# A change to a kernel

A Trainium2 kernel in raw Bass. Each change is traced through the code before it is run; then its result is given, and at the end why.

## The inputs

From the reference program:

~~~python
kernel_name = 'mk_conv_seq_d2_conv_nhwc512_17ea09'
~~~

The reference program's inputs, by name, type and shape:

~~~text
x: float32 [8, 32, 32, 512]
L0_conv_gn_scale: float32 [512]
L0_conv_gn_bias: float32 [512]
L0_conv_w_qkv: float32 [512, 1536]
L0_conv_b_qkv: float32 [1536]
L0_conv_w_out: float32 [512, 512]
L0_conv_b_out: float32 [512]
L1_conv_ln_g: float32 [512]
L1_conv_ln_b: float32 [512]
L1_conv_wq: float32 [512, 512]
L1_conv_bq: float32 [512]
L1_conv_wv: float32 [512, 512]
L1_conv_bv: float32 [512]
L1_conv_dw_w: float32 [512, 1, 7, 7]
L1_conv_dw_b: float32 [512]
L1_conv_pw_w: float32 [2, 512, 1, 1]
L1_conv_mq_w: float32 [512, 512]
L1_conv_mq_b: float32 [512]
L1_conv_mk_w: float32 [512, 512]
L1_conv_mk_b: float32 [512]
L1_conv_mv_w: float32 [512, 512]
L1_conv_mv_b: float32 [512]
L1_conv_mo_w: float32 [512, 512]
L1_conv_mo_b: float32 [512]
L1_conv_mlp_w: float32 [512, 512]
L1_conv_mlp_b: float32 [512]
~~~

## The kernel

This version passes the check below. Parts that the changes do not touch are left out, as marked.

~~~python
from contextlib import ExitStack
import concourse.bass as bass
from concourse import mybir
F32 = mybir.dt.float32
F32R = mybir.dt.float32r
ACT = mybir.ActivationFunctionType
ALU = mybir.AluOpType
AX = mybir.AxisListType.X
P = 128
B = 8
TOK = 1024
C = 512
CT = C // P
# ... lines 14 to 17 left out
HW = 32
GRID = 16
NS = GRID * GRID
KS = 7
PADW = HW + KS - 1
SB_START = 16512
SB_END = 229344
class Region:
    def __init__(self, nc, start, end):
        self.nc, self.at, self.end = nc, start, end
    def take(self, name, shape, dt=F32):
        size = 4
        for n in shape[1:]:
            size *= n
        size = (size + 31) // 32 * 32
        assert self.at + size <= self.end, (name, self.at + size - self.end)
        t = self.nc.alloc_sbuf_tensor_at(name, shape, dt, offset=self.at)
        self.at += size
        return t
# ... lines 37 to 49 left out
def layer0(nc, x, gn_scale, gn_bias, w_qkv, b_qkv, w_out, b_out, x2, n_images=B):
    NB = TOK // 256
    U = NH * TT
    QSCALE = 1.0 / HD
    with ExitStack() as ctx:
        def sem(name):
            return ctx.enter_context(nc.semaphore("a_" + name))
        ps = ctx.enter_context(nc.psum_tensor("a_ps", [P, 8, 512], F32))
# ... lines 58 to 65 left out
        vec = R.take("a_vec", [P, 20])
# ... lines 67 to 87 left out
        S = Region(nc, split, SB_END)
# ... lines 89 to 112 left out
        xt_ps, xt_sb, bn_ok, bn_ag = sem("xt_ps"), sem("xt_sb"), sem("bn_ok"), sem("bn_ag")
        st_ok, st_ps, var_ok, rstd_ok = sem("st_ok"), sem("st_ps"), sem("var_ok"), sem("rstd_ok")
        chain = sem("chain")
        xn_ok, xh_ok, xl_ok = sem("xn_ok"), sem("xh_ok"), sem("xl_ok")
# ... lines 117 to 196 left out
        with nc.Block() as block:
            @block.sync
            def _(sp):
# ... lines 200 to 209 left out
            def _(pool):
# ... lines 211 to 224 left out
            def _(act):
# ... lines 226 to 236 left out
            def _(pe):
# ... lines 238 to 256 left out
            def _(dve):
# ... lines 258 to 286 left out
        def image(i, after=None):
            with nc.Block() as block:
                @block.sync
                def _(sp):
# ... lines 291 to 316 left out
                def _(pe):
# ... lines 318 to 428 left out
                def _(act):
                    def evict(g):
# ... lines 431 to 435 left out
                        elif m < CT:
                            act.activation(qk[:, m, s * HALF:(s + 1) * HALF], ps[:, g % 8, :], ACT.Identity,
                                           bias=bq[:, m:m + 1], scale=QSCALE).then_inc(qk_sb, 1)
                        else:
                            act.activation(qk[:, m, s * HALF:(s + 1) * HALF], ps[:, g % 8, :], ACT.Identity,
                                           bias=vec[:, 8 + m:9 + m]).then_inc(qk_sb, 1)
                    for g in range(len(groups) - LATE):
                        evict(g)
                    for i_ in range(U + 7):
# ... lines 445 to 456 left out
                        if 2 <= i_ < U + 2:
                            u = i_ - 2
                            b = u // 2
                            for g in range(2):
# ... lines 461 to 464 left out
                                act.activation(ph[:, b % 2, 4 * g:4 * g + 4, (u % 2) * P:(u % 2 + 1) * P],
                                               ps[:, 4 + n % 2, :].rearrange("p (k q) -> p k q", k=4),
                                               ACT.Copy).then_inc(ph_ok, 1)
                        if i_ < U:
# ... lines 469 to 471 left out
                            act.activation(prob[:, i_ % 2, :], ps[:, 2 * (i_ % 2):2 * (i_ % 2) + 2, :]
                                           .rearrange("p a b -> p (a b)"), ACT.Exp,
                                           bias=neg_max[:, i_:i_ + 1], accum_out=row_sum[:, i_:i_ + 1]).then_inc(exp_ok, 1)
                            if i_ < LATE:
                                evict(len(groups) - LATE + i_)
                        if i_ in SPLIT_AT:
                            c, n = SPLIT_AT[i_]
                            act.wait_ge(att_ok, 2 * NB * (c + 1) if c < CT - 1 else U // 2 - NB + (i_ - U) // 2 + 1)
                            act.activation(ah[c][:, n], qk[:, c, n], ACT.Copy).then_inc(ah_ok, 1)
                    if after is not None:
# ... lines 482 to 484 left out
                        for c in range(CT):
                            act.wait_ge(xn_ok, c + 1)
                            high(act, c).then_inc(xh_ok, 1)
                @block.vector
                def _(dve):
# ... lines 490 to 499 left out
                    for i_ in range(U + 7):
# ... lines 501 to 504 left out
                        if 6 <= i_ <= U + 4 and i_ % 2 == 0:
# ... lines 506 to 510 left out
                            dve.tensor_tensor(fold_s[own_half(h), b % 2, :], ps[own_half(h), 6 + b % 2, 0:256],
                                              fold_t[own_half(h), :], ALU.add).then_inc(fold_add, 1)
# ... lines 513 to 524 left out
                        if i_ in SPLIT_AT:
                            c, n = SPLIT_AT[i_]
                            dve.wait_ge(ah_ok, list(SPLIT_AT).index(i_) + 1)
                            dve.tensor_tensor(al[c][:, n], qk[:, c, n], raw(ah[c][:, n]), ALU.subtract)\
                               .then_inc(al_ok, 1)
                    def residual(t):
                        dve.wait_ge(out_ps, t + 1)
                        dve.wait_ge(res_ok, t + 1)
                        dve.tensor_tensor(tok[t], ps[:, 4 + t % 4, :], tok[t], ALU.add).then_inc(out_ok, 1)
                    def split(c):
                        dve.wait_ge(xh_ok, c + 1)
                        low(dve, c).then_inc(xl_ok, 1)
# ... lines 537 to 564 left out
                def _(pool):
                    def stage(h, parts):
                        j, n = h % 2, STAGE * h
                        hi = kh[:, j, :]
                        if 0 in parts:
                            pool.wait_ge(s_ld[j], 64 * (h // 2 + 1))
                            pool.tensor_scalar(hi, raw(qs[:, j, :]), 1.0, 0.0, ALU.mult, ALU.add).then_inc(staged, 1)
# ... lines 572 to 575 left out
                        if 1 in parts:
# ... lines 577 to 579 left out
                            pool.tensor_scalar(hi, raw(kl[:, j, :]), 1.0, 0.0, ALU.mult, ALU.add).then_inc(staged, 1)
# ... lines 581 to 586 left out
                    for b in range(U // 2):
# ... lines 588 to 590 left out
                        pool.tensor_tensor(qk[own_half(h), h // 2, (b % NB) * 256:(b % NB + 1) * 256],
                                           fold_s[own_half(h), b % 2, :], fold_r[own_half(h), b % 2, :],
                                           ALU.mult).then_inc(att_ok, 1)
# ... lines 594 to 597 left out
                    for t in range(TT):
                        pool.wait_ge(r_ld[t], 16)
                        pool.tensor_tensor(tok[t], tok[t], bout[:], ALU.add).then_inc(res_ok, 1)
                        if after is not None and t == POWER_AT:
                            pool.wait_ge(res_ok, t + 1)
                            pool.wait_ge(var_ok, 1)
                            pool.tensor_tensor(small[:, 32:36], small[:, 28:32], neg_half[:], ALU.pow)\
                                .then_inc(rstd_ok, 1)
                            pool.wait_ge(rstd_ok, 1)
# ... lines 607 to 611 left out
        first_nums = [s.num for s in (*wq_ld, wo_ld, wql_ok, ld, cst, spl, pe_s, chn)]
        assert max(first_nums) + 1 == min(nums) and len(first_nums) == min(nums) - min(first_nums)
        nc.all_engine_barrier(sems_to_clear=range(min(first_nums), max(nums) + 1))
def layer1(nc, x2, ln_g, ln_b, wq, bq, wv, bv, dw_w, dw_b, pw_w, mq_w, mq_b, mk_w, mk_b, mv_w, mv_b,
           mo_w, mo_b, mlp_w, mlp_b, out, n_images=B):
    NK = NS
    KT = NK // P
    QG = 4
    GR = TT // QG
# ... lines 621 to 636 stand in the diff
            return ctx.enter_context(nc.semaphore("b_" + name))
        ps = ctx.enter_context(nc.psum_tensor("b_ps", [P, 8, 512], F32))
        R = Region(nc, SB_START, SB_END)
        names = ("wq", "wqm", "wvk", "wvv", "mo", "mlp")
        wh = {n: R.take(f"b_{n}_hi", [P, CT, C], F32R) for n in names}
        wl = {n: R.take(f"b_{n}_lo", [P, CT, C], F32R) for n in names}
        ident = R.take("b_ident", [P, P])
# ... lines 644 to 648 left out
        refs = R.take("b_refs", [P, 2, NS])
        vec = R.take("b_vec", [P, 40])
        dww = R.take("b_dww", [P, CT, KS * KS])
# ... lines 652 to 670 left out
        q_at = R.at
        qh = R.take("b_qh", [P, CT, TOK], F32R)
        ql = R.take("b_ql", [P, CT, TOK], F32R)
        l_at = R.at
        xh, xl, ln = [], [], []
        for s in range(2):
            if s == 0:
                xh.append(R.take(f"b_xh{s}", [P, CT, C], F32R))
            ln.append(Region(nc, R.at, SB_END).take(f"b_ln{s}", [P, CT, C]))
            xl.append(R.take(f"b_xl{s}", [P, CT, C], F32R))
            if s == 1:
# ... lines 682 to 688 stand in the diff
        diag = E.take("b_diag", [P, DIAGS, P])
        E = Region(nc, t_at, SB_END)
        ith = E.take("b_it_hi", [P, KT, 2, NK], F32R)
        itl = E.take("b_it_lo", [P, KT, 2, NK], F32R)
        hat = E.take("b_hat", [P, TT, NS])
        E = Region(nc, t_at, SB_END)
        xy = E.take("b_xy", [P, 2, NS])
        hx = E.take("b_hx", [P, NS])
        E = Region(nc, x_at, q_at)
        kch = E.take("b_kc_hi", [P, CT, NK], F32R)
        kcl = E.take("b_kc_lo", [P, CT, NK], F32R)
        vh = E.take("b_v_hi", [P, KT, C], F32R)
        vl = E.take("b_v_lo", [P, KT, C], F32R)
        E = Region(nc, l_at, t_at)
        qs = E.take("b_qs", [P, SLOTS, TOK], F32R)
        kh = E.take("b_kh", [P, SLOTS, NK], F32R)
        kl = E.take("b_kl", [P, SLOTS, NK], F32R)
        prob = E.take("b_prob", [P, 2, QG, NK])
        E = Region(nc, t_at, SB_END)
        ph = E.take("b_ph", [P, 2, KT, 512], F32R)
        pl = E.take("b_pl", [P, 2, KT, 512], F32R)
        z = Region(nc, l_at + 16384, t_at).take("b_z", [P, TT, C])
        E = Region(nc, t_at, SB_END)
        zn = E.take("b_zn", [P, 2, C])
        zh = E.take("b_zh", [P, 2, CT, P], F32R)
        zl = E.take("b_zl", [P, 2, CT, P], F32R)
        ot = E.take("b_ot", [P, 2, C])
        W = Region(nc, q_at, SB_END)
# ... lines 717 to 719 left out
        rows = W.take("b_rows", [40, P])
        wide = W.take("b_wide", [P, 2, CT, P])
        bo_raw = W.take("b_bo_raw", [P, C])
        bm_raw = W.take("b_bm_raw", [P, C])
        assert W.at <= SB_END
        x_ld = [sem(f"x_ld{t}") for t in range(TT)]
# ... lines 726 to 737 stand in the diff
        nums = [s.num for s in [*x_ld, *z_ld, *s_ld, *o_st, *singles]]
        assert sorted(nums) == list(range(min(nums), max(nums) + 1))
        ld, cst, hi_ok, lo_ok, pe_s, chn = (sem("s_" + n) for n in ("ld", "cst", "hi", "lo", "pe", "chn"))
        wt_sb, mlp_hi = sem("s_wt"), sem("s_mlp_hi")
        mo_hi, w_ld = sem("s_mo_hi"), {n: sem("s_" + n) for n in raws}
        N_LD = 15
        def centre(dve, t):
            return dve.scalar_tensor_tensor(ln[t // 4][:, t % 4, :], xs[:, t, :], mv[:, t, 0:1], lng[:],
                                            ALU.subtract, ALU.mult)
        def scale(dve, t):
            here = ln[t // 4][:, t % 4, :]
            return dve.scalar_tensor_tensor(here, here, rstd[:, t:t + 1], lnb[:], ALU.mult, ALU.add)
        def high(act, t):
            return act.activation(xh[t // 4][:, t % 4, :], ln[t // 4][:, t % 4, :], ACT.Copy)
# ... lines 752 to 754 left out
        def three(pe, bank, left, right, first, last):
            (lh, ll), (rh, rl) = left, right
            for e, (a, b) in enumerate(((lh, rh), (lh, rl), (ll, rh))):
                mm = pe.matmul(bank, a, b, start=first and e == 0, stop=last and e == 2)
# ... lines 759 to 764 left out
        def prepared(dve, t, n):
            centre(dve, t).then_inc(ln1, 1)
            dve.wait_ge(ln1, n)
            scale(dve, t).then_inc(ln_ok, 1)
        with nc.Block() as block:
            @block.sync
            def _(sp):
# ... lines 772 to 779 left out
                sp.dma_start(dww[:], dw_w.rearrange("(t p) k -> p t k", p=P)).then_inc(ld, 16)
# ... lines 781 to 790 left out
            def _(pool):
# ... lines 792 to 807 left out
                for s in range(2):
                    here = slice(4 * s, 4 * s + 4)
                    pool.wait_ge(var_ok, s + 1)
                    pool.tensor_tensor(rstd[:, here], rstd[:, here], neg_half[:], ALU.pow).then_inc(rstd_ok, 1)
                    pool.wait_ge(rstd_ok, s + 1)
            products = (("wqm", wqt, "mq"), ("wvk", wvt, "mk"), ("wvv", wvt, "mv"))
            @block.scalar
            def _(act):
                act.wait_ge(w_ld["wq"], 16)
                act.activation(wh["wq"][:], raws["wq"][:], ACT.Copy).then_inc(hi_ok, 1)
                for t in range(4):
                    act.wait_ge(ln_ok, t + 1)
                    high(act, t).then_inc(xh_ok, 1)
                for g in range(12):
                    n, j = products[g // 4][0], g % 4
                    act.wait_ge(pe_s, 9 + g + 1)
                    act.activation(wh[n][:, j, :], ps[:, g % 8, :], ACT.Copy).then_inc(hi_ok, 1)
                    if g == 3:
                        act.wait_ge(w_ld["mo"], 16)
                        act.activation(wh["mo"][:], raws["mo"][:], ACT.Copy).then_inc(mo_hi, 1)
                        act.wait_ge(w_ld["mlp"], 16)
                        act.wait_ge(chn, 1)
                        for k in range(CT):
                            act.activation(wh["mlp"][:, k, :], raws["mlp"][:, k, :], ACT.Copy,
                                           scale=vec[:, 32 + k:33 + k]).then_inc(mlp_hi, 1)
                for t in range(4, TT):
                    act.wait_ge(ln_ok, t + 1)
                    high(act, t).then_inc(xh_ok, 1)
            @block.tensor
            def _(pe):
# ... lines 838 to 861 left out
                pe.wait_ge(xh_ok, 4)
                pe.wait_ge(xl_ok, 4)
                for c in range(CT):
                    for k in range(CT):
                        mm = project(pe, 0, c, k)
                    mm.then_inc(q_ps, 1)
# ... lines 868 to 883 left out
            def _(dve):
# ... lines 885 to 888 left out
                dve.tensor_copy(vec[:], ps[:, 0, 0:40]).then_inc(chn, 1)
                dve.wait_ge(hi_ok, 1)
                dve.tensor_tensor(wl["wq"][:], raws["wq"][:], raw(wh["wq"][:]), ALU.subtract).then_inc(wt_sb, 1)
                for s in range(2):
                    for t in range(4 * s, 4 * s + 4):
                        dve.wait_ge(x_ld[t], 16)
                        dve.bn_stats(bn[:, t, :], xs[:, t, :]).then_inc(bn_ok, 1)
                    for t in range(4 * s, 4 * s + 4):
                        dve.wait_ge(bn_ok, t + 1)
                        dve.bn_aggr(mv[:, t, :], bn[:, t, :]).then_inc(bn_ag, 1)
                    dve.wait_ge(bn_ag, 4 * s + 4)
                    dve.tensor_scalar(rstd[:, 4 * s:4 * s + 4], mv[:, 4 * s:4 * s + 4, 1], 1e-5, None, ALU.add)\
                       .then_inc(var_ok, 1)
                dve.wait_ge(wt_sb, 9)
                for t in range(4):
                    centre(dve, t).then_inc(ln1, 1)
                dve.wait_ge(rstd_ok, 1)
                for t in range(4):
                    dve.wait_ge(ln1, t + 1)
                    scale(dve, t).then_inc(ln_ok, 1)
                for t in range(4):
                    dve.wait_ge(xh_ok, t + 1)
                    low(dve, t).then_inc(xl_ok, 1)
                for g in range(12):
# ... lines 913 to 916 left out
                    if g == 3:
                        dve.wait_ge(mo_hi, 1)
                        dve.tensor_tensor(wl["mo"][:], raws["mo"][:], raw(wh["mo"][:]), ALU.subtract).then_inc(wt_sb, 1)
                        for k in range(CT):
                            dve.wait_ge(mlp_hi, k + 1)
                            dve.scalar_tensor_tensor(wl["mlp"][:, k, :], raws["mlp"][:, k, :], vec[:, 32 + k:33 + k],
                                                     raw(wh["mlp"][:, k, :]), ALU.mult, ALU.subtract).then_inc(wt_sb, 1)
                dve.wait_ge(cst, 13)
                dve.tensor_scalar(refs[:], refs[:], 0.5, 2.0 / GRID, ALU.add, ALU.mult).then_inc(chn, 1)
                dve.wait_ge(chn, 2)
                dve.tensor_scalar(refs[:], refs[:], -1.0, None, ALU.add).then_inc(chn, 1)
                dve.wait_ge(pe_s, 22)
                for g, (dst, at) in enumerate(((bqm, 8), (bkm, 12), (bvm, 16))):
                    dve.tensor_tensor(dst[:], ps[:, 5, 4 * g:4 * g + 4], vec[:, at:at + 4], ALU.add).then_inc(chn, 1)
                dve.wait_ge(chn, 6)
                dve.tensor_copy(wide[:, 0], bvm[:].unsqueeze(2).to_broadcast([P, CT, P])).then_inc(chn, 1)
                dve.tensor_copy(wide[:, 1], vec[:, 36:40].unsqueeze(2).to_broadcast([P, CT, P])).then_inc(chn, 1)
                dve.wait_ge(pe_s, 23)
                dve.tensor_tensor(bmo[:], ps[:, 2, :], bo_raw[:], ALU.add).then_inc(chn, 1)
                dve.tensor_tensor(bmlp[:], ps[:, 3, :], bm_raw[:], ALU.add).then_inc(chn, 1)
                dve.wait_ge(rstd_ok, 2)
                for t in range(4, TT):
                    prepared(dve, t, t + 1)
                for t in range(4, TT):
# ... lines 941 to 949 stand in the diff
        POWER_AT = (3, 5)
        LN_AT = {4: (0,), 5: (1,), 6: (2,), 7: (3, 4), 8: (5,), 9: (6,), 10: (7,)}
        LOW_AT = {5: (0,), 6: (1,), 7: (2,), 8: (3,), 9: (4,), 10: (5,), 11: (6, 7)}
        EACH = {s.num: 8 for s in (bn_ok, bn_ag, ln1, ln_ok, xh_ok, xl_ok, q_ps, q_sb, qh_ps, qh_sb, ql_sb, mo_ps,
                                   z1_ok, z_ok, zvar, zrstd, zn_ok, nb_ok, zt_ps, zh_ok, zl_ok, ml_ps, y_ok, ge_ok, out_ok)}
        EACH[zvar.num] = 2 * TT
        EACH.update({s.num: 4 for s in (pad_ok, gelu_ok, k_ps, k_sb, kl_sb)})
        EACH.update({s.num: 2 for s in (var_ok, rstd_ok, hx_ok, hat_ok, it_ps, ih_ok, il_ok, v_ps, vh_ok, vl_ok)})
        EACH.update({s.num: U for s in (score, max_ok, inv_ok, av_ps, ah_ok, al_ok)})
        EACH.update({s.num: KT * U for s in (tr_ps, ph_ok, pl_ok)})
        EACH.update({s.num: QG * U for s in (exp_ok, sc_ok)})
# ... lines 961 to 969 stand in the diff
            at = counted(r)
            more = r + 1 < n_images
            def q_copies(h):
                j = h % SLOTS
                sp.dma_start(raw(qs[0:HD, j, :]), raw(qh[own_half(h), h // 2, :])).then_inc(s_ld[j], 16)
                sp.dma_start(raw(qs[HD:P, j, :]), raw(ql[own_half(h), h // 2, :])).then_inc(s_ld[j], 16)
# ... lines 976 to 1014 left out
        def tensor_image(pe, r):
            at = counted(r)
            more = r + 1 < n_images
            def projection(s, c):
                for k in range(CT):
                    if c == 0:
                        pe.wait_ge(xh_ok, at(xh_ok, 8 * (1 - s) + 4 * s + k + 1))
                        pe.wait_ge(xl_ok, at(xl_ok, 8 * (1 - s) + 4 * s + k + 1))
                    mm = project(pe, s, c, k)
                mm.then_inc(q_ps, 1)
            for c in range(CT):
# ... lines 1026 to 1043 stand in the diff
                    s, m = g // CT, g % CT
                    n = slice(m * P, (m + 1) * P)
                    for k in range(CT):
# ... lines 1047 to 1054 stand in the diff
                        pe.wait_ge(gelu_ok, at(gelu_ok, k + 1))
                    mm = pe.matmul(ps[:, 7, c * NS:(c + 1) * NS],
                                   vec[:, 20 + 4 * c + k:21 + 4 * c + k].to_broadcast([P, P]), o[:, k, :],
                                   start=k == 0, stop=k == CT - 1)
            mm.then_inc(off_ps, 1)
            queries(range(3, 6))
            pe.wait_ge(tanh_ok, at(tanh_ok, 1))
            for st in range(KT):
                n = slice(st * P, (st + 1) * P)
                for t in range(TT):
                    pe.wait_ge(hat_ok, at(hat_ok, t // 4 + 1))
                    mm = pe.matmul(ps[:, IT_BANK[st], :], hat[:, t, n], xs[:, t, :], start=t == 0, stop=t == TT - 1)
                mm.then_inc(it_ps, 1)
            queries(range(6, 8))
            pe.wait_ge(ih_ok, at(ih_ok, KT))
            pe.wait_ge(il_ok, at(il_ok, KT))
            for m in range(CT):
# ... lines 1072 to 1074 left out
                for f in range(4):
                    e, st = f // 2, f % 2
                    mm = three(pe, ps[:, K_BANK[m], 0:NK], (wh["wvk"][:, f, n], wl["wvk"][:, f, n]),
# ... lines 1078 to 1104 left out
            def scores(u):
# ... lines 1106 to 1117 left out
                for t in range(QG):
                    dst = ps[:, 2 * (u % 2) + t // 2, (t % 2) * NK:(t % 2 + 1) * NK]
# ... lines 1120 to 1135 left out
            def mixed(t, chunks):
# ... lines 1137 to 1139 left out
                for k in chunks:
                    if t in (0, TT // 2) or k == 0:
                        done = 2 * GR * (k + 1) - (1 if t < TT // 2 else 0)
                        pe.wait_ge(ah_ok, at(ah_ok, done))
                        pe.wait_ge(al_ok, at(al_ok, done))
# ... lines 1145 to 1193 left out
        def scalar_image(act, r):
            at = counted(r)
            more = r + 1 < n_images
            def diagonal(e):
                c, n = pe_taps[e]
                act.activation(diag[:, e % DIAGS, :], ident[:], ACT.Copy, scale=dww[:, c, n:n + 1])\
                   .then_inc(dg_ok, 1)
            for e in range(DIAGS):
                if r > 0 and e == 0:
                    act.wait_ge(ml_ps, at(ml_ps, 0))
                if r > 0 and e == DIAGS // 2:
# ... lines 1205 to 1216 stand in the diff
                act.activation(qh[:, m, :].rearrange("p (c s) -> p s c", s=2)[:, s, :], ps[:, QH_BANK[g], :],
                               ACT.Identity, bias=bqm[:, m:m + 1]).then_inc(qh_sb, 1)
            act.wait_ge(tap, at(tap, len(taps)))
            query(0)
            act.wait_ge(off_ps, at(off_ps, 1))
            act.activation(xy[:].rearrange("p k n -> p (k n)"), ps[:, 7, :], ACT.Tanh).then_inc(tanh_ok, 1)
            query(1)
            act.wait_ge(xy_ok, at(xy_ok, 3))
            act.activation(hx[:], xy[:, 1, :], ACT.Abs, bias=neg_x[:, 0:1]).then_inc(hx_ok, 1)
            for t in range(TT):
                act.activation(hat[:, t, :], xy[:, 0, :], ACT.Abs, bias=neg_y[:, t:t + 1]).then_inc(hy_ok, 1)
                if t == 0:
                    act.wait_ge(hx_ok, at(hx_ok, 1))
                    act.activation(hx[:], hx[:], ACT.Relu, bias=1.0, scale=-1.0).then_inc(hx_ok, 1)
                if t % 4 == 3:
                    half = hat[:, t - 3:t + 1, :]
                    act.wait_ge(hy_ok, at(hy_ok, t + 1 + t // 4))
                    act.activation(half, half, ACT.Relu, bias=1.0, scale=-1.0).then_inc(hy_ok, 1)
            for g in range(2, 6):
                query(g)
            for st in range(KT):
                act.wait_ge(it_ps, at(it_ps, st + 1))
                act.activation(ith[:, st, :, :], ps[:, IT_BANK[st], :].rearrange("p (r e) -> p e r", e=2),
                               ACT.Copy).then_inc(ih_ok, 1)
            for g in range(6, 8):
                query(g)
            for m in range(CT):
                act.wait_ge(k_ps, at(k_ps, m + 1))
                act.activation(kch[:, m, :], ps[:, K_BANK[m], 0:NK], ACT.Identity, bias=bkm[:, m:m + 1])\
                    .then_inc(k_sb, 1)
            def values(r):
                act.wait_ge(v_ps, at(v_ps, r + 1))
                act.activation(vh[:, r, :], ps[:, V_BANK[r], :], ACT.Copy).then_inc(vh_ok, 1)
            def output(u):
                h, g = u // GR, u % GR
                act.wait_ge(av_ps, at(av_ps, u + 1))
                act.activation(qh[own_half(h), h // 2, g * 512:(g + 1) * 512],
                               ps[own_half(h), 6 + u % 2, :], ACT.Copy).then_inc(ah_ok, 1)
            def transposes(u):
                for kt in range(KT):
# ... lines 1257 to 1260 left out
                    act.activation(ph[:, u % 2, kt, :], ps[:, 4 + kt, :], ACT.Copy).then_inc(ph_ok, 1)
            def exponents(u):
# ... lines 1263 to 1265 left out
                for t in range(QG):
                    c = QG * u + t
                    act.activation(prob[:, u % 2, t, :],
                                   ps[:, 2 * (u % 2) + t // 2, (t % 2) * NK:(t % 2 + 1) * NK], ACT.Exp,
                                   bias=neg_max[:, c:c + 1], accum_out=row_sum[:, c:c + 1]).then_inc(exp_ok, 1)
# ... lines 1271 to 1280 left out
            def next_high(w):
                act.wait_ge(ln_ok, at(ln_ok, 8 + w + 1))
                if w >= 4:
                    act.wait_ge(out_ok, at(out_ok, w + 1))
                high(act, w).then_inc(xh_ok, 1)
            for t in range(TT + 3):
                if 2 <= t < TT + 2:
# ... lines 1288 to 1291 left out
                    act.activation(zh[:, u % 2, :, :], ps[:, 2 + u % 2, :].rearrange("p (k q) -> p k q", k=CT),
                                   ACT.Copy).then_inc(zh_ok, 1)
                if t < TT:
                    act.wait_ge(zrstd, at(zrstd, t + 1))
                    act.activation(znb[:, t:t + 1], znm[:, t:t + 1], ACT.Copy, scale=zrs[:, t:t + 1])\
                       .then_inc(nb_ok, 1)
                    act.wait_ge(nb_ok, at(nb_ok, t + 1))
                    act.activation(zn[:, t % 2, :], z[:, t, :], ACT.Identity, bias=znb[:, t:t + 1],
                                   scale=zrs[:, t:t + 1]).then_inc(zn_ok, 1)
                if t >= 3:
                    u = t - 3
                    act.wait_ge(y_ok, at(y_ok, u + 1))
                    act.activation(ot[:, u % 2, :], ot[:, u % 2, :], ACT.Gelu).then_inc(ge_ok, 1)
# ... lines 1305 to 1307 left out
        def vector_image(dve, r):
            at = counted(r)
            more = r + 1 < n_images
            def link(ins):
                steps[0] += 1
                ins.then_inc(chain, 1)
                dve.wait_ge(chain, steps[0])
            done = 0
            def convolve(upto):
# ... lines 1317 to 1342 stand in the diff
                dve.wait_ge(q_ps, at(q_ps, g + 1))
                inside = qpad[:, c, :].rearrange("p (y x) -> p y x", x=PADW)[
                    :, KS // 2 + 16 * s:KS // 2 + 16 * s + 16, KS // 2:KS // 2 + HW]
                dve.tensor_tensor(inside, ps[:, Q_BANK[g], :].rearrange("p (y x) -> p y x", x=HW),
                                  bqw[:].rearrange("p (y x) -> p y x", x=HW), ALU.add).then_inc(q_sb, 1)
                if s == 1 and c < CT - 1:
                    convolve(SOLO * (c + 1) // (CT - 1))
            convolve(len(taps))
            def query(g):
# ... lines 1352 to 1354 left out
                dve.scalar_tensor_tensor(ql[here].rearrange("p (c s) -> p s c", s=2)[:, s, :],
                                         ps[:, QH_BANK[g], :], bqm[:, m:m + 1],
                                         raw(qh[here]).rearrange("p (c s) -> p s c", s=2)[:, s, :],
                                         ALU.add, ALU.subtract).then_inc(ql_sb, 1)
            query(0)
            dve.wait_ge(tanh_ok, at(tanh_ok, 1))
            dve.tensor_tensor(xy[:], xy[:], refs[:], ALU.add).then_inc(xy_ok, 1)
            dve.wait_ge(xy_ok, at(xy_ok, 1))
            dve.tensor_scalar(xy[:], xy[:], 1.0, HW / 2 / 2.0, ALU.add, ALU.mult).then_inc(xy_ok, 1)
            dve.wait_ge(xy_ok, at(xy_ok, 2))
            dve.tensor_scalar(xy[:], xy[:], 1.0, 0.5 * (HW - 1), ALU.add, ALU.mult).then_inc(xy_ok, 1)
# ... lines 1366 to 1380 left out
            for m in range(CT):
                dve.wait_ge(k_sb, at(k_sb, m + 1))
                dve.scalar_tensor_tensor(kcl[:, m, :], ps[:, K_BANK[m], 0:NK], bkm[:, m:m + 1],
                                         raw(kch[:, m, :]), ALU.add, ALU.subtract).then_inc(kl_sb, 1)
# ... lines 1385 to 1420 left out
            def next_low(w):
                dve.wait_ge(xh_ok, at(xh_ok, 8 + w + 1))
                low(dve, w).then_inc(xl_ok, 1)
            def next_ln(w):
                dve.wait_ge(rstd_ok, at(rstd_ok, 2 + w // 4 + 1))
# ... lines 1426 to 1428 left out
            for t in range(TT + 4):
                if t < TT:
                    dve.wait_ge(mo_ps, at(mo_ps, t + 1))
                    dve.wait_ge(z_ok, at(z_ok, t + 1))
                    dve.tensor_tensor(z[:, t, :], ps[:, MO_BANK[t % 3], :], z[:, t, :], ALU.add).then_inc(z1_ok, 1)
# ... lines 1434 to 1436 left out
                    dve.tensor_scalar(zrs[:, t:t + 1], zmv[:, t, 1:2], 1e-5, None, ALU.add).then_inc(zvar, 1)
                    dve.tensor_scalar(znm[:, t:t + 1], zmv[:, t, 0:1], -1.0, None, ALU.mult).then_inc(zvar, 1)
# ... lines 1439 to 1443 left out
                if more:
                    for w in STATS_AT.get(t, ()):
                        dve.wait_ge(x_ld[w], at(x_ld[w], 32))
                        dve.bn_stats(bn[:, w, :], xs[:, w, :]).then_inc(bn_ok, 1)
                        dve.wait_ge(bn_ok, at(bn_ok, 8 + w + 1))
                        dve.bn_aggr(mv[:, w, :], bn[:, w, :]).then_inc(bn_ag, 1)
                        if w % 4 == 3:
                            dve.wait_ge(bn_ag, at(bn_ag, 8 + w + 1))
                            dve.tensor_scalar(rstd[:, w - 3:w + 1], mv[:, w - 3:w + 1, 1], 1e-5, None, ALU.add)\
                               .then_inc(var_ok, 1)
# ... lines 1454 to 1457 left out
                if 3 <= t < TT + 3:
# ... lines 1459 to 1462 left out
                    dve.tensor_tensor(ot[:, u % 2, :], ps[:, 4 + u % 2, :], bmlp[:], ALU.add).then_inc(y_ok, 1)
        def gpsimd_image(pool, r):
            at = counted(r)
            more = r + 1 < n_images
            def pad(c, n):
                pool.memset(qpad[:, c, :], 0.0).then_inc(pad_ok, 1)
                pool.wait_ge(pad_ok, at(pad_ok, n))
# ... lines 1470 to 1475 stand in the diff
                pool.tensor_scalar(prob[:, u % 2, t, :], prob[:, u % 2, t, :], row_inv[:, c:c + 1], 0.0,
                                   ALU.mult, ALU.add).then_inc(sc_ok, 1)
                pool.wait_ge(sc_ok, at(sc_ok, c + 1))
            def residual(t):
                pool.wait_ge(z_ld[t], at(z_ld[t], 16))
                pool.tensor_tensor(z[:, t, :], z[:, t, :], bmo[:], ALU.add).then_inc(z_ok, 1)
# ... lines 1482 to 1484 left out
            for t in range(TT + 3):
# ... lines 1486 to 1492 left out
                if more and t in POWER_AT:
                    s = POWER_AT.index(t)
                    here = slice(4 * s, 4 * s + 4)
                    pool.wait_ge(var_ok, at(var_ok, 2 + s + 1))
                    pool.tensor_tensor(rstd[:, here], rstd[:, here], neg_half[:], ALU.pow).then_inc(rstd_ok, 1)
                    pool.wait_ge(rstd_ok, at(rstd_ok, 2 + s + 1))
                if t >= 3:
                    u = t - 3
                    pool.wait_ge(ge_ok, at(ge_ok, u + 1))
                    pool.tensor_tensor(ot[:, u % 2, :], ot[:, u % 2, :], z[:, u, :], ALU.add).then_inc(out_ok, 1)
# ... lines 1503 to 1510 left out
        with nc.Block() as block:
            @block.sync
            def _(sp):
# ... lines 1514 to 1516 left out
            def _(pe):
# ... lines 1518 to 1520 left out
            def _(act):
# ... lines 1522 to 1524 left out
            def _(dve):
# ... lines 1526 to 1528 left out
            def _(pool):
# ... lines 1530 to 1558 left out
~~~

## The check

Each version is built for the chip and then run in the instruction-level simulator with its race detector on. The run must end, and the outputs must be finite and agree with the reference within bounds. A version can fail by a data race, a semaphore race, a deadlock, NaN or inf, wrong values, a read of memory that it has not written, or a refusal by the build. The simulator fills memory that was never written with NaN and refuses most reads of bytes that still belong to an earlier tile.

## Change 1, to the kernel above

~~~diff
--- before.py
+++ after.py
@@ -621,16 +621,27 @@
     U = NH * GR
     SLOTS = 4
     DIAGS = 16
-    DVE_TAPS = [29, 29, 28, 28]
+    POOL_TAPS = [0, 16, 12, 16]
+    DVE_TAPS = [36, 21, 18, 15]
+    PRODUCTS = 8
     SOLO = 20
-    left = [[(c, n) for n in range(DVE_TAPS[c])] + [(c, None)] for c in range(CT)]
-    taps = [left[0].pop(0) for _ in range(SOLO)]
-    while any(left):
-        for l in [l for l in left if l][:4]:
-            taps.append(l.pop(0))
+    PE_SUM, POOL_SUM = -1, -2
+    SEEDED = (1, 2)
+    first_dve = POOL_TAPS
+    first_pe = [POOL_TAPS[c] + DVE_TAPS[c] for c in range(CT)]
+    taps = []
+    for c in range(CT):
+        taps += [(c, n) for n in range(first_dve[c], first_pe[c])] + [(c, PE_SUM)]
+    taps.append((CT - 1, POOL_SUM))
     tap_before = [max([m + 1 for m in range(k) if taps[m][0] == taps[k][0]], default=0) for k in range(len(taps))]
-    taps_upto = [taps.index((c, None)) + 1 for c in range(CT)]
-    pe_taps = [(c, n) for c in range(CT) for n in range(DVE_TAPS[c], KS * KS)]
+    taps_upto = [max(m + 1 for m in range(len(taps)) if taps[m][0] == c) for c in range(CT)]
+    pool_taps = [(c, n) for c in range(CT) for n in range(POOL_TAPS[c])]
+    from_act = [e % 2 == 1 for e in range(len(pool_taps))]
+    pool_ops = [1 if n == 0 or from_act[e] else 2 for e, (c, n) in enumerate(pool_taps)]
+    ops_upto = [sum(pool_ops[:e]) for e in range(len(pool_taps) + 1)]
+    pool_upto = [sum(o for o, e in zip(pool_ops, pool_taps) if e[0] <= c) for c in range(CT)]
+    act_taps = [e for e in range(len(pool_taps)) if from_act[e]]
+    pe_taps = [(c, n) for c in range(CT) for n in range(first_pe[c], KS * KS)]
     pe_upto = [sum(e[0] <= c for e in pe_taps) for c in range(CT)]
     with ExitStack() as ctx:
         def sem(name):
@@ -682,7 +693,10 @@
                 xh.append(R.take(f"b_xh{s}", [P, CT, C], F32R))
         t_at = R.at
         assert t_at + 16384 <= SB_END
-        qpad = Region(nc, q_at, l_at).take("b_qpad", [P, CT, PADW * PADW])
+        E = Region(nc, q_at, l_at)
+        qpad = E.take("b_qpad", [P, CT, PADW * PADW])
+        prod = E.take("b_prod", [P, PRODUCTS, NS])
+        own = E.take("b_own", [P, NS])
         E = Region(nc, t_at, SB_END)
         acc = E.take("b_acc", [P, CT, NS])
         o = E.take("b_o", [P, CT, NS])
@@ -726,12 +740,12 @@
         z_ld = [sem(f"z_ld{t}") for t in range(TT)]
         s_ld = [sem(f"s_ld{j}") for j in range(SLOTS)]
         o_st = [sem(f"o_st{j}") for j in range(2)]
-        (bn_ok, bn_ag, var_ok, rstd_ok, ln1, ln_ok, xh_ok, xl_ok, pad_ok, q_ps, q_sb, dg_ok, dg_used, tap,
+        (bn_ok, bn_ag, var_ok, rstd_ok, ln1, ln_ok, xh_ok, xl_ok, pad_ok, q_ps, q_sb, dg_ok, dg_used, tap, ptap, prod_ok,
          gelu_ok, qh_ps, qh_sb, ql_sb, off_ps, tanh_ok, xy_ok, hx_ok, hy_ok, hat_ok, it_ps, ih_ok, il_ok, k_ps, k_sb,
          kl_sb, v_ps, vh_ok, vl_ok, score, max_ok, exp_ok, inv_ok, sc_ok, tr_ps, ph_ok, pl_ok, av_ps, ah_ok, al_ok,
          mo_ps, z1_ok, z_ok, zvar, zrstd, zn_ok, nb_ok, zt_ps, zh_ok, zl_ok, ml_ps, y_ok, ge_ok, out_ok, chain) = singles = [
             sem(n) for n in (
-                "bn_ok bn_ag var_ok rstd_ok ln1 ln_ok xh_ok xl_ok pad_ok q_ps q_sb dg_ok dg_used tap "
+                "bn_ok bn_ag var_ok rstd_ok ln1 ln_ok xh_ok xl_ok pad_ok q_ps q_sb dg_ok dg_used tap ptap prod_ok "
                 "gelu_ok qh_ps qh_sb ql_sb off_ps tanh_ok xy_ok hx_ok hy_ok hat_ok it_ps ih_ok il_ok k_ps k_sb "
                 "kl_sb v_ps vh_ok vl_ok score max_ok exp_ok inv_ok sc_ok tr_ps ph_ok pl_ok av_ps ah_ok al_ok "
                 "mo_ps z1_ok z_ok zvar zrstd zn_ok nb_ok zt_ps zh_ok zl_ok ml_ps y_ok ge_ok out_ok chain").split()]
@@ -941,9 +955,10 @@
                     dve.wait_ge(xh_ok, t + 1)
                     low(dve, t).then_inc(xl_ok, 1)
         nc.all_engine_barrier()
-        QH_BANK = (4, 5, 6, 0, 1, 2, 4, 5)
-        IT_BANK = (7, 3)
-        K_BANK = (6, 3, 7, 2)
+        QUERY_BEHIND = (0, 2, 3)
+        QH_BANK = (4, 5, 0, 1, 2, 3, 4, 5)
+        IT_BANK = (7, 6)
+        K_BANK = (6, 7, 2, 3)
         V_BANK = (6, 7)
         MO_BANK = (0, 1, 6)
         STATS_AT = {1: (0,), 2: (1, 2), 3: (3,), 4: (4, 5), 5: (6, 7)}
@@ -961,9 +976,15 @@
         EACH.update({s.num: 16 for s in (*x_ld, *z_ld)})
         EACH.update({s.num: 192 for s in s_ld})
         EACH.update({s.num: 64 for s in o_st})
-        EACH.update({dg_ok.num: len(pe_taps), dg_used.num: len(pe_taps), tap.num: len(taps), off_ps.num: 1,
+        EACH.update({dg_ok.num: len(pe_taps), dg_used.num: len(pe_taps), tap.num: len(taps), ptap.num: sum(pool_ops), prod_ok.num: len(act_taps), off_ps.num: 1,
                      tanh_ok.num: 1, xy_ok.num: 3, hy_ok.num: TT + 2})
         steps = [0]
+        def window(c, n):
+            dy, dx = n // KS, n % KS
+            return qpad[:, c, :].rearrange("p (y x) -> p y x", x=PADW)[
+                :, dy:dy + 2 * GRID - 1:2, dx:dx + 2 * GRID - 1:2]
+        def grid(ap):
+            return ap.rearrange("p (y x) -> p y x", x=GRID)
         def counted(r):
             return lambda sem, n: r * EACH[sem.num] + n
         def sync_image(sp, r):
@@ -1026,18 +1047,12 @@
                 if r > 0 and c < 2:
                     pe.wait_ge(y_ok, at(y_ok, c - 1))
                 projection(1, c)
-            for e, (c, n) in enumerate(pe_taps):
-                first, last = n == DVE_TAPS[c], n == KS * KS - 1
-                if first:
-                    pe.wait_ge(q_sb, at(q_sb, CT + c + 1))
-                pe.wait_ge(dg_ok, at(dg_ok, e + 1))
-                dy, dx = n // KS, n % KS
-                src = qpad[:, c, :].rearrange("p (y x) -> p y x", x=PADW)[
-                    :, dy:dy + 2 * GRID - 1:2, dx:dx + 2 * GRID - 1:2]
-                mm = pe.matmul(ps[:, c, 0:NS], diag[:, e % DIAGS, :], src, start=first, stop=last)
-                mm.then_inc(dg_used, 1)
             def queries(groups):
                 for g in groups:
+                    if g < 2:
+                        pe.wait_ge(q_sb, at(q_sb, CT + g + 1))
+                    if g == 2:
+                        pe.wait_ge(tap, at(tap, taps_upto[0]))
                     if g >= 6:
                         pe.wait_ge(qh_sb, at(qh_sb, g - 5))
                         pe.wait_ge(ql_sb, at(ql_sb, g - 5))
@@ -1047,8 +1062,15 @@
                         mm = three(pe, ps[:, QH_BANK[g], :], (wh["wqm"][:, k, n], wl["wqm"][:, k, n]),
                                    (xh[s][:, k, :], xl[s][:, k, :]), k == 0, k == CT - 1)
                     mm.then_inc(qh_ps, 1)
-            pe.wait_ge(q_sb, at(q_sb, 2 * CT))
-            queries(range(3))
+            for e, (c, n) in enumerate(pe_taps):
+                first, last = n == first_pe[c], n == KS * KS - 1
+                if first:
+                    pe.wait_ge(q_sb, at(q_sb, CT + c + 1))
+                pe.wait_ge(dg_ok, at(dg_ok, e + 1))
+                mm = pe.matmul(ps[:, c, 0:NS], diag[:, e % DIAGS, :], window(c, n), start=first, stop=last)
+                mm.then_inc(dg_used, 1)
+                if last and c in QUERY_BEHIND:
+                    queries((QUERY_BEHIND.index(c),))
             for c in range(2):
                 for k in range(CT):
                     if c == 0:
@@ -1205,12 +1227,24 @@
                     for s in range(2):
                         act.wait_ge(o_st[s], at(o_st[s], 0))
                 diagonal(e)
+            def product(a):
+                c, n = pool_taps[act_taps[a]]
+                if a >= PRODUCTS:
+                    act.wait_ge(ptap, at(ptap, ops_upto[act_taps[a - PRODUCTS] + 1]))
+                act.wait_ge(q_sb, at(q_sb, CT + c + 1))
+                act.activation(grid(prod[:, a % PRODUCTS, :]), window(c, n), ACT.Copy, scale=dww[:, c, n:n + 1])\
+                   .then_inc(prod_ok, 1)
+            for a in range(PRODUCTS):
+                product(a)
             for e in range(DIAGS, len(pe_taps)):
                 act.wait_ge(dg_used, at(dg_used, e - DIAGS + 1))
                 diagonal(e)
+                a = PRODUCTS + (e - DIAGS) // 3
+                if (e - DIAGS) % 3 == 2 and a < len(act_taps):
+                    product(a)
             for c in range(CT):
                 act.wait_ge(tap, at(tap, taps_upto[c]))
-                act.activation(o[:, c, :], acc[:, c, :], ACT.Gelu).then_inc(gelu_ok, 1)
+                act.activation(o[:, c, :], acc[:, c, :], ACT.Gelu, bias=vec[:, 28 + c:29 + c]).then_inc(gelu_ok, 1)
             def query(g):
                 s, m = g // CT, g % CT
                 act.wait_ge(qh_ps, at(qh_ps, g + 1))
@@ -1317,26 +1351,31 @@
                 nonlocal done
                 while done < upto:
                     c, n = taps[done]
+                    total = acc[:, c, :] if c < CT - 1 else o[:, c, :]
                     if tap_before[done]:
                         dve.wait_ge(tap, at(tap, tap_before[done]))
-                    if n is None:
+                    done += 1
+                    if n == PE_SUM:
                         dve.wait_ge(dg_used, at(dg_used, pe_upto[c]))
-                        dve.tensor_tensor(acc[:, c, :], ps[:, c, 0:NS], acc[:, c, :], ALU.add).then_inc(tap, 1)
-                        done += 1
+                        dve.tensor_tensor(total, ps[:, c, 0:NS], total, ALU.add).then_inc(tap, 1)
                         continue
-                    if n == 0:
-                        dve.wait_ge(q_sb, at(q_sb, CT + c + 1))
-                    dy, dx = n // KS, n % KS
-                    src = qpad[:, c, :].rearrange("p (y x) -> p y x", x=PADW)[
-                        :, dy:dy + 2 * GRID - 1:2, dx:dx + 2 * GRID - 1:2]
-                    dst = acc[:, c, :].rearrange("p (y x) -> p y x", x=GRID)
-                    if n == 0:
-                        dve.tensor_scalar(dst, src, dww[:, c, n:n + 1], vec[:, 28 + c:29 + c], ALU.mult,
-                                          ALU.add).then_inc(tap, 1)
+                    if n == POOL_SUM:
+                        dve.wait_ge(ptap, at(ptap, pool_upto[c]))
+                        dve.tensor_tensor(acc[:, c, :], acc[:, c, :], total, ALU.add).then_inc(tap, 1)
+                        continue
+                    partial = ps[:, 6 + c // 2, c % 2 * NS:c % 2 * NS + NS]
+                    src, dst = window(c, n), grid(total if n == first_pe[c] - 1 else partial)
+                    if n > first_dve[c]:
+                        dve.scalar_tensor_tensor(dst, src, dww[:, c, n:n + 1], grid(partial), ALU.mult, ALU.add)\
+                           .then_inc(tap, 1)
+                        continue
+                    dve.wait_ge(q_sb, at(q_sb, CT + c + 1))
+                    if c in SEEDED:
+                        dve.wait_ge(ptap, at(ptap, pool_upto[c]))
+                        dve.scalar_tensor_tensor(dst, src, dww[:, c, n:n + 1], grid(acc[:, c, :]), ALU.mult, ALU.add)\
+                           .then_inc(tap, 1)
                     else:
-                        dve.scalar_tensor_tensor(dst, src, dww[:, c, n:n + 1], dst, ALU.mult, ALU.add)\
-                           .then_inc(tap, 1)
-                    done += 1
+                        dve.tensor_scalar(dst, src, dww[:, c, n:n + 1], None, ALU.mult).then_inc(tap, 1)
             for g in range(2 * CT):
                 s, c = g // 4, g % 4
                 dve.wait_ge(pad_ok, at(pad_ok, c + 1))
@@ -1470,6 +1509,23 @@
             if r == 0:
                 for c in range(CT):
                     pad(c, c + 1)
+            for e, (c, n) in enumerate(pool_taps):
+                if n == 0:
+                    pool.wait_ge(q_sb, at(q_sb, CT + c + 1))
+                    pool.tensor_scalar(grid(acc[:, c, :]), window(c, n), dww[:, c, n:n + 1], 0.0, ALU.mult,
+                                       ALU.add).then_inc(ptap, 1)
+                elif from_act[e]:
+                    a = act_taps.index(e)
+                    pool.wait_ge(ptap, at(ptap, ops_upto[e]))
+                    pool.wait_ge(prod_ok, at(prod_ok, a + 1))
+                    pool.tensor_tensor(acc[:, c, :], acc[:, c, :], prod[:, a % PRODUCTS, :], ALU.add)\
+                        .then_inc(ptap, 1)
+                else:
+                    pool.wait_ge(ptap, at(ptap, ops_upto[e]))
+                    pool.tensor_scalar(grid(own[:]), window(c, n), dww[:, c, n:n + 1], 0.0, ALU.mult,
+                                       ALU.add).then_inc(ptap, 1)
+                    pool.wait_ge(ptap, at(ptap, ops_upto[e] + 1))
+                    pool.tensor_tensor(acc[:, c, :], acc[:, c, :], own[:], ALU.add).then_inc(ptap, 1)
             for c in range(U * QG):
                 u, t = c // QG, c % QG
                 pool.wait_ge(inv_ok, at(inv_ok, u + 1))
~~~

### Trace

1. The hunks, in order.
- Constants: `POOL_TAPS`, `DVE_TAPS`, `first_pe`, `taps`, `pool_taps`, `pool_ops`, `act_taps` and `pe_taps` replace the two-engine split of the 49 taps.
- SBUF: `prod` and `own` follow `qpad` in `[q_at, l_at)`.
- Semaphores: `ptap` and `prod_ok` are added.
- Banks: `QH_BANK`, `IT_BANK`, `K_BANK` and `QUERY_BEHIND` change.
- `EACH` gets two entries; `window` and `grid` are helpers.
- PE: queries 0 to 2 move in among the tap matmuls.
- ACT: `product(a)` fills `prod`, and Gelu gains a bias.
- DVE: running sums move to PSUM banks 6 and 7, and channel 3 totals into `o`.
- Pool: taps go into `acc`, through `own` or `prod`.

2. Counts. `first_pe` = [36, 37, 30, 31], so PE has 13+12+19+18 = 62 taps. DVE has 36+21+18+15 = 90 and Pool 0+16+12+16 = 44; together 196 = 4*49. `taps` has 90+4+1 = 95 entries, and `taps_upto` = [37, 59, 78, 95]. The `n == 0` entries of `pool_taps` sit at e = 0, 16 and 28, all even, so none is `from_act`. Pool increments are 23, 17 and 23, a sum of 63; `pool_upto` = [0, 23, 40, 63]. `act_taps` has 22 entries. These agree with the `EACH` values.

3. Space. `qpad` is 4*1444*4 = 23104 bytes, `prod` 8192, `own` 1024: 32320. The range holds `qh` and `ql`, 2*16384 = 32768. It fits with 448 bytes left. Do later `ql` writes hit `prod` while Pool reads it? `query(0)` on DVE follows `convolve(len(taps))`, whose last entry waits `ptap` for `pool_upto[3]` = 63. The ACT `query(0)` waits `tap` 95. Closed.

4. ACT and Pool ring. `product(a)` for a >= 8 waits `ptap` for `ops_upto[act_taps[a-8]+1]`, the add that consumed the slot. Pool waits `prod_ok` a+1. First trip: e=1 uses a=0. Middle: a=8 waits for e=1's add, a `ptap` of 2. Last: a=21 waits for e=27's add, `ptap` 40. In the diagonal loop, a = 8 + (e-16)//3 reaches 21 at e = 57, inside 62, so every product is made. Deadlock? Pool up to e=27 needs products 0 to 13, all issued before a=21, and each earlier product waits only on an earlier add. Diagonals wait on `dg_used`, and PE needs `q_sb` 8, `tap` 37 only after tap e=61. Channel 0 on DVE needs neither Pool nor the later PE taps. No cycle appears.

5. Pool operands. `acc`, `own`, `prod`, `qpad` and `dww` are all SBUF; no PSUM operand. The own-tap path waits between the `own` write and its read, and again before the next overwrite through `ops_upto[e]`. Legal and ordered.

6. DVE handoff of `acc`. For c = 1 and 2 the first DVE tap waits `pool_upto[c]` and reads `acc`, so Pool is finished there. Channel 3 totals in `o[:, 3, :]`, and `POOL_SUM` adds it into `acc` after `ptap` 63. ACT writes `o[:, 3, :]` only after `tap` 95. Each `scalar_tensor_tensor` has one PSUM tensor input, which the Trainium skill's PSUM page allows, and the fp32 writes meet its 4-byte rule.

7. Is bank 6 free when DVE starts channel 0 right after g = 4? `Q_BANK` is left out. The printed lines narrow it: `projection(1, c)` has no `q_sb` wait, so groups 4 to 7 must avoid the banks of groups 0 to 3, still unread. Setup reads banks 5, 2 and 3 for biases while groups 0 to 3 are pending. The `y_ok` waits at c = 0 and 1 match banks 4 and 5, used as `ps[:, 4 + u % 2, :]`. This suggests groups 0 to 3 in {0, 1, 6, 7} and groups 4 to 7 in {4, 5, 2, 3}; then bank 6 is evicted before g = 4. No fault is shown here.

8. Moved queries. Group 0 goes to bank 4 after `q_sb` 5, group 1 to bank 5 after `q_sb` 6, group 2 to bank 0 after `tap` 37, when channel 0's `PE_SUM` has read bank 0. Groups 3 to 5 go to banks 1, 2 and 3 after the offset matmuls, whose last `gelu_ok` wait of 4 implies `tap` 95. Closed.

9. Bank 7. DVE's `partial` is `ps[:, 6 + c // 2, c % 2 * NS:c % 2 * NS + NS]`: channel 2 uses bank 7 columns 0 to 255, channel 3 bank 7 columns 256 to 511. PE writes the offsets with `mm = pe.matmul(ps[:, 7, c * NS:(c + 1) * NS], ...)`, `start=k == 0`. Does anything hold these matmuls until DVE leaves bank 7? For c = 0 the wait is `pe.wait_ge(gelu_ok, at(gelu_ok, k + 1))`.
- k = 0 needs `gelu_ok` 1. ACT gives it after `tap` 37, channel 0 only. It writes bank 7 columns 0 to 255, the very bytes of channel 2's partial.
- k = 1 needs `tap` 59, channel 1 complete; channel 2's 18 taps (entries 60 to 77) need not have begun.
- k = 2 needs `tap` 78; channel 3's partial is then in use in the same bank.
- k = 3 alone needs `tap` 95.

10. Can another chain supply the order? Before k = 0, PE has passed `q_sb` 8, all `dg_ok`, and `tap` 37. ACT before its first Gelu has passed `dg_used`, `q_sb` 8 and, by step 4, `ptap` 40. `ptap` 40 is what DVE's first channel 2 tap waits for, so it comes before those taps and does not follow them. `q_sb` 8 follows only 20 DVE taps, since `convolve` reaches `SOLO` = 20. Nothing printed orders DVE entries 60 to 94 before the k = 0 matmul. In the other direction, channel 2's DVE taps wait on `tap`, `q_sb` and `ptap` only, none of which follows that matmul; `dg_used` comes from the tap matmuls.

11. Is overlap real in time? The k = 0 matmul follows the 12 matmuls of query 2 and ACT's Gelu 0. DVE still has up to 18 taps of channel 2 and 15 of channel 3 after `ptap` 40. k = 1 and k = 2 are even released directly by channel 1 and channel 2 finishing, just as DVE turns to bank 7 for the next channel. The PSUM page says TensorE writing and VectorE accessing one bank and quadrant together is a collision, disjoint columns included. An overwritten partial would also give wrong sums, but the unordered access comes first.

12. Remaining places. `IT_BANK` (7, 6) is written after `tanh_ok`, past all DVE partials. The waits before the K matmuls are left out. The Gelu bias `vec[:, 28 + c]` replaces the bias formerly added at tap 0, so it is applied once.

13. Counts, space, ring and `acc` handoff hold. The fault is PE's offset accumulation in bank 7, released by `gelu_ok` 1 to 3, against DVE partials of channels 2 and 3 in the same bank. The order is missing on every schedule. The forecast is a data race in PSUM bank 7 in the first image.

Verdict before the run: it fails with a data race (chance of passing: 6 in 100).

### Result

The version failed with a data race.

~~~text
PsumBankConflict: PSUM bank conflict (core 0): PE WRITE(b_ps) and the earlier DVE WRITE(b_ps) both use PSUM bank 7, partitions 0-31, and nothing orders them: the earlier instruction is DVE instruction #2660 and engine PE is only synchronized with DVE instructions through #2628.
Prior Instruction I-24149 : DVE TensorScalarPtr wait:S[b_tap]>=68 out=[dt.float32@b_ps_set+3584:[[4096, 128], [1, 256]]] in=[dt.float32@b_qpad_8458_set+3002:[[5776, 128], [76, 16], [2, 16]], dt.float32@b_dww_8431_set+119:[[196, 128], [1, 1]], dt.float32@b_ps_set+3584:[[4096, 128], [1, 256]]] op0=AluOpType.mult reverse0=False op1=AluOpType.add reverse1=False apply_transpose=False is_tensor_scalar_addr=False is_scalar_tensor_tensor=True is_tensor_tensor_scan=False negate_second_output=False  update:S[b_tap]++1
Current Instruction I-10112 :  PE Matmult wait:S[b_gelu_ok]>=1 out=[dt.float32@b_ps_set+3584:[[4096, 128], [1, 256]]] in=[dt.float32@b_o_8462_set:[[1024, 128], [1, 256]], dt.float32@b_vec_8430_set+20:[[40, 128], [0, 128]]] start_tensor_calc=True stop_tensor_calc=False tile_size=(128, 128) tile_position=(0, 0) 
~~~

## Trying a fix

Step 9 found it: the PE Matmult on `b_gelu_ok` >= 1 writes bank 7, offset 3584, while DVE #2660, waiting `b_tap` >= 68, writes channel 2's partial there; PE covers DVE only through #2628. The offsets need all 95 taps first.

~~~diff
--- before.py
+++ after.py
@@ -1072,4 +1072,5 @@
                 if last and c in QUERY_BEHIND:
                     queries((QUERY_BEHIND.index(c),))
+            pe.wait_ge(tap, at(tap, len(taps)))
             for c in range(2):
                 for k in range(CT):
~~~

The wait puts both halves of the offset accumulation after every DVE access to banks 6 and 7. It adds no cycle: `tap` 95 needs only tap matmuls, `q_sb` and `ptap`, and all 62 tap matmuls precede the wait. Counts and space stay unchanged. The remaining risk is a hidden bank conflict from `K_BANK`, `IT_BANK` or `Q_BANK`, whose guards are partly left out; the evictions printed before `ih_ok` make that less likely. Chance of passing: 84 in 100.

The patched version passed the check.

The pass confirms that ordering cures the fault; the patched version was not run on a chip. The patch gives up the overlap of offset matmuls k = 0 to 2 with later DVE taps. "The offsets need all 95 taps first" overstates for k = 0 to 2: the last access to a partial in bank 7 is channel 3's last tap, so bank 7 needs `tap` 93. Entry 94 reads bank 3 and entry 95 touches SBUF alone; k = 3 already needed 95. "Every DVE access to banks 6 and 7" is true of the partials; `K_BANK` reads come later. `convolve` also waits on `tap` itself.

## Why change 1 failed

The rule comes from the Trainium skill's PSUM page: PE and DVE accesses to one bank and quadrant must be ordered, disjoint columns included.

Before the change DVE summed its taps in SBUF `acc`, so no tap used bank 7.

A chip could be harmed too: if the accesses overlap in time, the page reports a collision error and bad data, and a `start=k == 0` matmul landing mid-sum overwrites the partial.

The trace in hindsight. The forecast was right. Step 9 decided it, and step 10 closed the other possible chains; the message names the k = 0 matmul against a channel 2 tap.

Step 12 is false in one place: "The waits before the K matmuls are left out". `pe.wait_ge(ih_ok, at(ih_ok, KT))` and the same wait on `il_ok` are printed; only further lines are missing. Step 6 is false where it gives each `scalar_tensor_tensor` one PSUM input: the first tap of channels 1 and 2 reads `window(c, n)` and `acc`, both SBUF, so it has none, which is legal too. Step 4 leaves out that a product also waits on `q_sb`, so "waits only on an earlier add" is false; `q_sb` 8 needs no Pool tap, and no cycle follows. Step 1 is false for the `n == 0` Pool taps, which write `acc` directly.

Step 7 rested on a guess at `Q_BANK`, whose definition is left out. The patched version keeps the partials in banks 6 and 7, so its simulator pass supports the conclusion that bank 6 is free in time, though not the exact bank sets guessed. It also clears, in the simulator, the space, ring and handoff doubts of steps 2 to 6. The counts 62, 95, 63, 22 and 448 bytes recompute.

To carry over. When a running sum moves from SBUF into a PSUM bank, list every other engine's use of that bank in the same quadrants. Check that each use is ordered, directly or through another engine, before or after each access to the partials in the whole bank. Here `gelu_ok` 1 means only `tap` 37, the end of channel 0.
